# A change to a kernel

A Trainium2 kernel in raw Bass. Each change is traced through the code before it is run; then its result is given, and at the end why.

## The inputs

The reference program's inputs, by name, type and shape:

~~~text
L0_attn_x: float32 [4, 1024, 128]
L0_attn_wq: float32 [128, 128]
L0_attn_wk: float32 [128, 128]
L0_attn_wv: float32 [128, 128]
L0_attn_wo_w: float32 [128, 128]
L0_attn_wo_b: float32 [128]
L0_ffn_gate_w: float32 [128, 8]
L0_ffn_gate_b: float32 [8]
L0_ffn_w1: float32 [8, 128, 512]
L0_ffn_b1: float32 [8, 512]
L0_ffn_w2: float32 [8, 512, 128]
L0_ffn_b2: float32 [8, 128]
L1_attn_Wq: float32 [128, 128]
L1_attn_Wk: float32 [128, 128]
L1_attn_Wv: float32 [128, 128]
L1_attn_Wo: float32 [128, 128]
L1_ffn_w_gate: float32 [352, 128]
L1_ffn_w_up: float32 [352, 128]
L1_ffn_w_down: float32 [128, 352]
~~~

## The kernel

This version passes the check below. Parts that the changes do not touch are left out, as marked.

~~~python
import math
from contextlib import ExitStack
import concourse.bass as bass
from concourse import mybir
P = 128
HALF = 512
TH = HALF // P
DK = 8
G = 4
NG = 4
T = 8
NH = 2
E, FC = 8, 4
BLK = 16
FP4_STEPS = 12
STEPS = [[(0, g, qh, kt) for g in range(NG) for qh in range(NH) for kt in range(T)],
         [(1, g, qh, kt) for g in range(NG) for qh in range(NH) for kt in range(TH * (qh + 1))]]
QUADS = [[(layer, g, qt, kh) for g in range(NG) for qt in range(T)
          for kh in range(NH if layer == 0 else 1 + qt // TH)] for layer in range(2)]
QPG = [len(q) // NG for q in QUADS]
UNITS = [(e, th, fc) for e in range(E) for th in range(NH) for fc in range(FC)]
EARLY = QPG[0] + 3
class Plan:
    def __init__(self, a, b, ahead, quad_slots, lead=0, gap=0, unit_slots=0, ahead_at=0, free_at=0,
                 ffn_at=0, every=1):
        self.a, self.b, self.ahead, self.ffn_at, self.every = a, b, ahead, ffn_at, every
        self.place = [0, 0]
        self.slots = []
        steps = [None] * lead + (STEPS[0] if a else []) + (STEPS[1] if b else []) + [None] * gap
        for i, s in enumerate(steps):
            self.slot(i)["step"] = s
        quads = ((QUADS[0][EARLY:] if a else []) + (QUADS[1] if b else [])
                 + (QUADS[0][:EARLY] if ahead else []))
        assert len(quads) == len(quad_slots)
        if a:
            for u in range(len(UNITS)):
                i = u * unit_slots // len(UNITS)
                self.slot(i)["m1"].append(("unit", u))
                self.slot(i + 1)["y"] = u
        for q, i in zip(quads, quad_slots):
            self.slot(i)["quad"] = q
            layer, g, qt, kh = q
            if qt == T - 1 and kh == NH - 1:
                self.slot(i)["combine"] = (layer, g)
                self.put(i + 1, ("mtr", layer, g))
        n = None
        for i, s in enumerate(steps):
            if s is None:
                continue
            layer, g, qh, kt = s
            self.slot(i + 1)["pv"] = s
            if kt == (T if layer == 0 else TH * (qh + 1)) - 1:
                self.slot(i + 1)["out"] = (layer, g, qh)
                at = self.put(i + 2, ("fin", layer, g, qh))
                if g == NG - 1 and qh == NH - 1:
                    at = max(self.put(at + 1, ("of", layer, i_)) for i_ in range(NH))
                    for i_ in range(NH):
                        self.put(at + 1, ("fp", layer, i_))
        if b:
            self.prepare(1, 0, 0)
        if ahead:
            self.prepare(0, ahead_at, free_at)
        self.number()
    def slot(self, i):
        while len(self.slots) <= i:
            self.slots.append(dict(step=None, pv=None, out=None, quad=None, combine=None, y=None,
                                   m1=[], m2=[], dve=[], sp=[], small=[[] for _ in range(4)]))
        return self.slots[i]
    def put(self, i, event):
        while True:
            s = self.slot(i)
            if event[0] in ("fin", "mtr") or len(s["m1"]) + len(s["m2"]) < 2:
                s["m2"].append(event)
                return i
            i += 1
    def chain(self, layer, i, steps, every=1):
        place = max(self.place[layer], 4 * i)
        at = []
        for e in steps:
            self.slot(place // 4)["small"][place % 4].append(e)
            at.append(place // 4)
            place += every
        self.place[layer] = place
        return at
    def prepare(self, layer, at, free):
        i = self.chain(layer, at, [("stats", layer, t) for t in range(0, T, 2)] + [("means", layer, t) for t in range(0, T, TH)]
                       + [("var", layer)])[-1]
        self.slot(i)["dve"].append(("stat", layer))
        i = self.chain(layer, i + 1, [("norm", layer, t) for t in range(0, T, 2)])[-1]
        for h in range(NH):
            i = self.put(i + 1, ("xT", layer, h))
        first = i
        for q in range(2):
            for h in range(NH):
                for part in (("a", "b") if layer == 0 else ("",)):
                    i = self.put(i + self.every if part != "b" else i, ("pj", layer, q, h, part))
                self.slot(i + 1)["dve"].append(("parts", layer, q, h))
            self.slot(i + 2)["sp"].append(("store", layer, q))
            self.slot(max(i + 3, free))["sp"].append(("load", layer, q))
        if layer == 0:
            i = self.put(i + 1, ("lg",))
            at = self.chain(layer, i + 1, [("best", t) for t in range(0, T, 2)] + [("which", t) for t in range(0, T, 2)]
                            + [("diff",)])[-1]
            self.slot(at)["dve"].append(("gates",))
            at = self.chain(layer, at + 1, [("soft", 0), ("soft", 1), ("soft", 2), ("hits",), ("weigh",), ("cw",)])[-1]
            i2 = max(at, free + 4)
            for h in range(NH):
                i2 = self.put(i2 + 1, ("cT", h))
        i = max(i, free)
        for h in range(NH):
            i = self.put(i + 1, ("v", layer, h))
        if layer == 1:
            for h in range(NH):
                j = self.chain(layer, max(first, self.ffn_at), [("xq", h, k) for k in range(FP4_STEPS)])[-1]
                i = self.put(max(i, j) + 1, ("xqT", h))
            for t in range(T):
                i = self.put(i + 1, ("gu", t, 0))
                i = self.put(i + 1, ("gu", t, 1))
                at = self.chain(layer, i + 1, [("hq", t, k) for k in range(FP4_STEPS)], self.every)
                j = self.put(at[-1] + 1, ("turn", t))
                j = self.put(j + 1, ("down", t))
                i = max(i, at[3])
    def number(self):
        self.misc, self.steps, self.quads, self.outs, self.fins, self.mtrs = {}, {}, {}, {}, {}, {}
        self.combines, self.parts, self.masks, self.at = {}, {}, {}, {}
        for i, s in enumerate(self.slots):
            for e in s["m1"] + s["m2"] + s["dve"] + s["sp"]:
                self.at[e] = i
            for e in s["m1"] + s["m2"]:
                self.misc[e] = len(self.misc)
                if e[0] == "fin":
                    self.fins[e[1:]] = len(self.fins)
                if e[0] == "mtr":
                    self.mtrs[e[1:]] = len(self.mtrs)
            for d, key in ((self.steps, "step"), (self.quads, "quad"), (self.outs, "out"), (self.combines, "combine")):
                if s[key] is not None:
                    d[s[key]] = len(d)
            if s["step"] is not None and s["step"][0] == 1 and s["step"][3] // TH == s["step"][2]:
                self.masks[s["step"]] = len(self.masks)
            for e in s["dve"]:
                if e[0] == "parts":
                    self.parts[e[1:]] = len(self.parts)
MAIN = list(range(len(QUADS[0]) - EARLY + len(QUADS[1])))
PRE = Plan(False, False, True, quad_slots=list(range(22, 22 + EARLY)))
FIRST = Plan(True, False, True, quad_slots=MAIN[:len(QUADS[0]) - EARLY] + list(range(70, 70 + EARLY)), gap=34,
             unit_slots=78, ahead_at=30, free_at=65)
MID = Plan(True, True, True, quad_slots=MAIN + list(range(93, 93 + EARLY)), unit_slots=108, ahead_at=50, free_at=68,
           every=2)
NEAR = Plan(True, True, False, quad_slots=MAIN, unit_slots=108, every=2)
LAST = Plan(False, True, False, quad_slots=list(range(15, 15 + 48)), lead=30, ffn_at=9)
def two_layer_block(nc, x, wqa0, wqb0, wka0, wkb0, wv0, wo0, gate_w, gate_b, w1, b1, w2, b2wo,
                    wq1, wk1, wv1, wo1, wg, wu, wd, rope_c, rope_s, ident_d, diag_d, expert_d, out,
                    scratch):
    f32, bf16, u32 = mybir.dt.float32, mybir.dt.bfloat16, mybir.dt.uint32
    f32, bf16, u32 = mybir.dt.float32, mybir.dt.bfloat16, mybir.dt.uint32
    ALU, ACT, X = mybir.AluOpType, mybir.ActivationFunctionType, mybir.AxisListType.X
    B, S, D = x.shape
    H = NG * G
    F = w1.shape[2]
    F1 = wg.shape[0]
    FH = F1 // 2
    FC1 = -(-F1 // P)
    FL = F1 - (FC1 - 1) * P
    SCALE = 1.0 / math.sqrt(DK)
    EPS = 1e-5
    VW = 16
    OW = 32
    MROW = 6 * DK
    ROWS = MROW + 2
    NEG = -1e30
    ctx = ExitStack()
    with ctx:
        def sb(name, shape, dt=f32):
            return ctx.enter_context(nc.sbuf_tensor(name, shape, dt))
        def ps(name, width):
            return ctx.enter_context(nc.psum_tensor(name, [P, width], f32))
        batch_sems = []
        def sem(name, body=True):
            s = ctx.enter_context(nc.semaphore(name))
            if body:
                batch_sems.append(s)
            return s
        names = ["wqa0", "wqb0", "wka0", "wkb0", "wv0", "wo0", "wq1", "wk1", "wv1", "wo1"]
        W = {n: sb("s_" + n, [P, D]) for n in names}
        gw = sb("gw", [P, E])
        gb = sb("gb", [P, E])
        b1s = sb("b1s", [P, E * FC])
        b2s = sb("b2s", [E + 1, D])
        rc = sb("rc", [P, S])
        rs = sb("rs", [P, S])
        ident = sb("ident", [P, P])
        diag = sb("diag", [P, HALF])
        expert = sb("expert", [P, E])
        wgT = sb("wgT", [P, F1])
        wuT = sb("wuT", [P, F1])
# ... lines 196 to 210 left out
        rb = sb("rb", [P, 2, HALF])
        parts = sb("parts", [P, 2, 3, S], bf16)
        QX = [sb(f"QX{i}", [P, H // 2, S], bf16) for i in range(2)]
        KX = [sb(f"KX{i}", [P, H // 2, S], bf16) for i in range(2)]
        VX = [sb(f"VX{i}", [P, T, H * VW]) for i in range(2)]
        PR = sb("PR", [P, 2, G * HALF])
# ... lines 217 to 227 left out
        topi = sb("topi", [P, T, 8], u32)
        topf = sb("topf", [P, T, 2])
        dv = sb("dv", [P, T])
        ev = sb("ev", [P, T])
        ev1 = sb("ev1", [P, T])
        p1 = sb("p1", [P, T])
        p2 = sb("p2", [P, T])
        hit1 = sb("hit1", [P, T, E])
        hit2 = sb("hit2", [P, T, E])
        cw = sb("cw", [P, T, E])
        cw_n = sb("cw_n", [P, T, E + 1])
        cT = sb("cT", [E + 1, S])
        th = sb("th", [P, FH])
        hs = sb("hs", [P, F1])
        yq = sb("yq", [P, HALF])
        bq = sb("bq", [P, HALF])
        hq = sb("hq", [P, F1])
        NB = (2 * FC1 * D + F1) // BLK
        am = sb("am", [P, NB])
        sc = sb("sc", [P, NB])
        ri = sb("ri", [P, NB])
        xqT = sb("xqT", [P, S])
        hqT = sb("hqT", [P, FC1, P])
        pE = ps("pE", 2 * HALF)
        pM = ps("pM", 2 * HALF)
        pO = ps("pO", HALF)
        pX = [ps(f"pX{i}", HALF) for i in range(2)]
        pY = ps("pY", HALF)
        s_w = sem("s_w", False)
        s_clr = sem("s_clr", False)
        s_pre = sem("s_pre", False)
        s_wq = sem("s_wq", False)
        s_wt = sem("s_wt", False)
        s_we = sem("s_we", False)
        s_dve0 = sem("s_dve0", False)
        s_x = sem("s_x")
        s_xc = sem("s_xc")
        s_xa = sem("s_xa")
        s_ew = sem("s_ew")
        s_out = sem("s_out")
        s_var = sem("s_var")
        s_rstd = sem("s_rstd")
        s_xn = sem("s_xn")
        s_sum = sem("s_sum")
        s_hi = sem("s_hi")
        s_rem = sem("s_rem")
        s_mid = sem("s_mid")
        s_lo = sem("s_lo")
        s_scr = sem("s_scr")
        s_op = sem("s_op")
        s_dv = sem("s_dv")
        s_ev = sem("s_ev")
        s_cw = sem("s_cw")
        s_sc = sem("s_sc")
        s_ex = sem("s_ex")
        s_dm = sem("s_dm")
        s_pv = sem("s_pv")
        s_mx = sem("s_mx")
        s_mr = sem("s_mr")
        s_ng = sem("s_ng")
        s_row = sem("s_row")
        s_oT = sem("s_oT")
        s_mb = sem("s_mb")
        s_mf = [sem(f"s_mf{i}") for i in range(2)]
        s_hu = sem("s_hu")
        s_yf = sem("s_yf")
        s_th = sem("s_th")
        s_hq = sem("s_hq")
        s_xq = sem("s_xq")
        s_dve = sem("s_dve")
        def operand(t, h, lo, hi, rows):
            r = 64 * (h % 2)
            return t[r:r + rows, h // 2, lo:hi]
        x_v = x.rearrange("b (t p) d -> b p t d", p=P)
        out_v = out.rearrange("b (t p) d -> b p t d", p=P)
        set_rows = [[scratch[layer, q].rearrange("(p o) j r n -> o (j r) p n", o=2) for q in range(2)]
                    for layer in range(2)]
        PARTS = ((0, 0, 1, 1, 0, 2), (0, 1, 0, 1, 2, 0))
        o_up, o_dn, o_end = FC1 * D, 2 * FC1 * D, 2 * FC1 * D + F1
        PRf = PR[:, :, :].rearrange("p a n -> p (a n)")
        raw, raw_y, raw_b = PRf[:, 0:o_end], PRf[:, o_end:2 * o_end], PRf[:, 2 * o_end:3 * o_end]
        loads = [(W[n][:, :], a) for n, a in zip(names, (wqa0, wqb0, wka0, wkb0, wv0, wo0, wq1, wk1, wv1, wo1))]
        loads += [(gw[:, :], gate_w), (gb[:, :], gate_b), (b1s[:, :], b1), (b2s[:, :], b2wo),
                  (rc[:, :], rope_c), (rs[:, :], rope_s), (ident[:, :], ident_d),
                  (diag[:, :], diag_d), (expert[:, :], expert_d)]
        for o, w in ((0, wg), (o_up, wu)):
            for c in range(FC1):
                n = min(P, F1 - P * c)
                loads.append((raw[0:n, o + D * c:o + D * c + D], w[P * c:P * c + n, :]))
        loads.append((raw[:, o_dn:o_end], wd))
        def expert_load(e):
            return ((w1r[:, e % 2, :], w1[e]), (w2r[:, e % 2, :, :], w2[e].rearrange("(c p) d -> p c d", p=P)))
        loads += [*expert_load(0), *expert_load(1)]
        LOADED = 16 * len(loads)
        def copy(dst, src):
            return nc.scalar.activation(dst, src, ACT.Copy)
        def mm(dst, lhsT, rhs, start=True, stop=True, **kw):
            return nc.tensor.matmul(dst, lhsT, rhs, start=start, stop=stop, **kw)
        def turn(dst, src):
            return nc.tensor.transpose(dst, src, ident[0:src.shape[0], 0:src.shape[0]])
        v = nc.vector
        links, dve_sem = [0], [s_dve0]
        def link(ins):
            links[0] += 1
            ins.then_inc(dve_sem[0], 1)
            nc.vector.wait_ge(dve_sem[0], links[0])
        def fp4_step(k, src, y, bb, dd, n):
            nb = n // BLK
            K = 2.0 ** 22 + 1.0
            M = 1.5 * 2.0 ** 22
            blocks = lambda t: t.rearrange("p (n k) -> p n k", k=BLK)
            wide = lambda t: t[:, 0:nb].rearrange("p (n o) -> p n o", o=1).to_broadcast([P, nb, BLK])
            if k == 0:
                return v.tensor_reduce(am[:, 0:nb], blocks(src), axis=X, op=ALU.max, apply_absolute_value=True)
            if k == 1:
                return v.tensor_scalar(sc[:, 0:nb], am[:, 0:nb], 1.0 / 6.0, 1e-12, ALU.mult, ALU.max)
# ... lines 344 to 362 left out
        with nc.Block() as block:
            @block.sync
            def _(sp):
                sp.wait_ge(s_clr, 1)
                for dst, src in loads:
                    sp.dma_start(dst, src).then_inc(s_w, 16)
            @block.gpsimd
            def _(pool):
                nc.gpsimd.memset(raw, 0.0).then_inc(s_clr, 1)
                nc.gpsimd.memset(minus_half[:, :], -0.5).then_inc(s_pre, 1)
                nc.gpsimd.memset(cw_n[:, :, :], 1.0).then_inc(s_pre, 1)
                for i in range(2):
                    nc.gpsimd.memset(VX[i][:, :, :], 0.0).then_inc(s_pre, 1)
                    nc.gpsimd.memset(KX[i][:, :, :], 1.0).then_inc(s_pre, 1)
                nc.gpsimd.memset(mparts[1][:, :, :], NEG).then_inc(s_pre, 1)
                pool.wait_ge(s_pre, 7)
                for i in range(2):
                    ones = VX[i][:, :, :].rearrange("p t (h w) -> p (t h) w", w=VW)[:, :, DK:DK + 1]
                    nc.gpsimd.memset(ones, 1.0).then_inc(s_pre, 1)
            @block.scalar
            def _(act):
                act.wait_ge(s_wt, 1)
                copy(wgT[:, :], pE[:, 0:F1]).then_inc(s_we, 1)
                act.wait_ge(s_wt, 2)
                copy(wuT[:, :], pM[:, 0:F1]).then_inc(s_we, 1)
                act.wait_ge(s_wt, 3)
                copy(wdT[:, 0:FC1 - 1, :], pO[:, 0:(FC1 - 1) * P]).then_inc(s_we, 1)
                copy(wdT[0:FL, FC1 - 1, :], pO[0:FL, (FC1 - 1) * P:FC1 * P]).then_inc(s_we, 1)
                act.wait_ge(s_w, LOADED)
                act.wait_ge(s_pre, 9)
            @block.tensor
            def _(pe):
# ... lines 395 to 398 left out
                        n = min(P, F1 - P * c)
                        last = turn(dst[:, P * c:P * c + n], raw[0:n, o + D * c:o + D * c + D])
                    last.then_inc(s_wt, 1)
                for c in range(FC1):
                    n = min(P, F1 - P * c)
                    last = turn(pO[0:n, P * c:P * c + P], raw[:, o_dn + P * c:o_dn + P * c + n])
                last.then_inc(s_wt, 1)
                pe.wait_ge(s_we, 4)
                pe.wait_ge(s_pre, 9)
            @block.vector
            def _(dve):
                dve.wait_ge(s_w, LOADED)
                for k in range(FP4_STEPS - 1):
                    link(fp4_step(k, raw, raw_y, raw_b, raw, o_end))
                fp4_step(FP4_STEPS - 1, raw, raw_y, raw_b, raw, o_end).then_inc(s_wq, 1)
                dve.wait_ge(s_we, 4)
                link(v.memset(pO[:, :], 0.0))
                dve.wait_ge(s_pre, 9)
        def body(plan, x_next, out_prev):
            misc, fills = plan.misc, len(plan.misc)
            n_a = len(STEPS[0]) if plan.a else 0
            mx_a = len(QUADS[0]) - EARLY if plan.a else 0
            loaded = {layer: k + 1 for k, layer in enumerate([1] * plan.b + [0] * plan.ahead)}
            group = {}
            for k, key in enumerate(plan.mtrs):
                group[key] = k
            def filled(e):
                return misc[e] + 1
            def read(e):
                return s_mf[misc[e] % 2], misc[e] // 2 + 1
            def events(s):
                return [(misc[e], e) for e in s["m2"]]
            with nc.Block() as block:
                @block.sync
                def _(sp):
                    if plan.ahead:
                        if plan.a:
                            sp.wait_ge(s_xc, 1)
                        sp.dma_start(x_in[:, :, :], x_next).then_inc(s_x, 16)
                    for s in plan.slots:
                        for e in s["sp"]:
                            layer = e[1]
                            if e[0] == "store":
                                q = e[2]
                                for a, s_part in enumerate((s_hi, s_mid, s_lo)):
                                    sp.wait_ge(s_part, plan.parts[layer, q, NH - 1] + 1)
                                    for j in range(6):
                                        if PARTS[q][j] == a:
                                            sp.dma_start(scratch[layer, q, :, j], parts[:, q, a, :]).then_inc(s_scr, 16)
                            else:
                                q = e[2]
                                sp.wait_ge(s_scr, 96 * (2 * loaded[layer] - 1 + q))
                                if layer == 0 and plan.a:
                                    sp.wait_ge(s_sc, 4 * n_a)
                                    sp.wait_ge(s_mx, 4 * mx_a)
                                for o in range(2):
                                    sp.dma_start((QX, KX)[q][layer][64 * o:64 * o + MROW, :, :],
                                                 set_rows[layer][q][o]).then_inc(s_op, 16)
                        for k, e in events(s):
                            if e[0] == "mtr":
                                layer, g = e[1:]
                                sp.wait_ge(*read(e))
                                if layer == 0 and g == 0 and plan.a:
                                    sp.wait_ge(s_sc, 4 * n_a)
                                for j in range(G):
                                    h = G * g + j
                                    for a in range(2):
                                        r = 64 * (h % 2) + MROW + a
                                        sp.dma_start(QX[layer][r:r + 1, h // 2, :].rearrange("o (q n) -> o q n", n=P),
                                                     mT[T * j:T * j + T, a, :]).then_inc(s_row, 16)
                        if s["y"] is not None and (s["y"] + 1) % (NH * FC) == 0:
                            e = s["y"] // (NH * FC)
                            sp.wait_ge(s_hu, s["y"] + 1)
                            if e < E - 1:
                                sp.wait_ge(s_mb, filled(("unit", s["y"] + 1)))
                            for dst, src in expert_load((e + 2) % E):
                                sp.dma_start(dst, src).then_inc(s_ew, 16)
                    if plan.b:
                        sp.wait_ge(*read(max([("fp", 1, NH - 1), ("down", T - 1)], key=misc.get)))
                        sp.dma_start(out_prev, x_b[:, :, :]).then_inc(s_out, 16)
                        sp.wait_ge(s_out, 16)
                    if plan.a:
                        sp.wait_ge(s_ew, 32 * E)
                    sp.wait_ge(s_scr, 192 * len(loaded))
                    sp.wait_ge(s_op, 64 * len(loaded))
                    if group:
                        sp.wait_ge(s_row, 128 * len(group))
                @block.gpsimd
                def _(pool):
                    stats_done = 0
                    waiting = []
                    for i, s in enumerate(plan.slots):
                        for n, layer, q, h in waiting:
                            pool.wait_ge(s_mid, n + 1)
                            if layer == 1:
                                pool.wait_ge(*read(("pj", 1, q, h, "")))
                            nc.gpsimd.tensor_tensor(parts[:, q, 2, HALF * h:HALF * h + HALF], rb[:, n % 2, :],
                                                    parts[:, q, 1, HALF * h:HALF * h + HALF],
                                                    ALU.subtract).then_inc(s_lo, 1)
                        waiting = []
                        for e in s["dve"]:
                            if e[0] == "stat":
                                stats_done += 1
                                pool.wait_ge(s_var, stats_done)
                                nc.gpsimd.tensor_tensor(rstd[:, :], var[:, :], minus_half[:, :],
                                                        ALU.pow).then_inc(s_rstd, 1)
                            if e[0] == "parts":
                                _, layer, q, h = e
                                n = plan.parts[layer, q, h]
                                waiting.append((n, layer, q, h))
                                if layer == 0:
                                    pool.wait_ge(s_hi, n + 1)
                                    nc.gpsimd.tensor_tensor(rb[:, n % 2, :], ra[:, n % 2, :],
                                                            parts[:, q, 0, HALF * h:HALF * h + HALF],
                                                            ALU.subtract).then_inc(s_rem, 1)
                        for k, e in events(s):
                            if e[0] == "pj" and e[4] == "b":
                                n = plan.parts[e[1:4]]
                                pool.wait_ge(*read(e[:4] + ("a",)))
                                pool.wait_ge(*read(e))
                                nc.gpsimd.tensor_tensor(ra[:, n % 2, :], ra[:, n % 2, :], rb[:, n % 2, :],
                                                        ALU.add).then_inc(s_sum, 1)
                        if s["step"] in plan.masks:
                            layer, g, qh, kt = s["step"]
                            n = plan.steps[s["step"]]
                            off = P * (kt - TH * qh)
                            pool.wait_ge(s_ex, 4 * (n + 1))
                            blk = PR[:, n % 2, :].rearrange("p (j n) -> p j n", j=G)[:, :, off:off + P]
                            nc.gpsimd.affine_select(out=blk, in_=blk, compare_op=ALU.is_ge, fill=0.0, base=0,
                                                    pattern=[[0, G], [1, P]], channel_multiplier=-1).then_inc(s_dm, 1)
                @block.scalar
                def _(act):
                    if plan.a:
                        copy(xnT_a[:, :], xnT[:, :]).then_inc(s_xa, 1)
                    def exps(s, js):
                        if s["step"] is None:
                            return
                        layer, g, qh, kt = s["step"]
                        n = plan.steps[s["step"]]
                        off = 0 if layer == 0 else max(0, P * (kt - TH * qh))
                        if n >= 2:
                            act.wait_ge(s_pv, n - 1)
                        for j in js:
                            k = 4 * n + j
                            act.wait_ge(s_sc, k + 1)
                            bank = HALF * (k % 2)
                            nc.scalar.activation(PR[:, n % 2, HALF * j + off:HALF * j + HALF],
                                                 pE[:, bank + off:bank + HALF], ACT.Exp,
                                                 scale=SCALE).then_inc(s_ex, 1)
                    for i, s in enumerate(plan.slots):
                        exps(s, (0, 1))
                        for e in s["m1"]:
                            u = e[1]
                            ex, _, fc = UNITS[u]
                            k = misc[e]
                            act.wait_ge(s_mb, k + 1)
                            if u >= 2:
                                act.wait_ge(s_hu, u - 1)
                            nc.scalar.activation(hid[u % 2][:, :], pX[k % 2][:, :], ACT.Relu,
                                                 bias=b1s[:, FC * ex + fc:FC * ex + fc + 1]).then_inc(s_mf[k % 2], 1)
                        if s["out"] is not None:
                            k = plan.outs[s["out"]]
                            act.wait_ge(s_pv, plan.steps[s["pv"]] + 1)
                            if k >= 2:
                                act.wait_ge(s_mb, filled(("fin",) + list(plan.outs)[k - 2]))
                            copy(oT[k % 2][:, :], pO[:, :]).then_inc(s_oT, 1)
                        for e in s["dve"]:
                            if e[0] == "parts":
                                _, layer, q, h = e
                                n = plan.parts[layer, q, h]
                                half = slice(HALF * h, HALF * h + HALF)
                                if layer == 0:
                                    if plan.b:
                                        act.wait_ge(s_scr, 192)
                                    act.wait_ge(s_sum, n + 1 - (2 * NH if plan.b else 0))
                                    copy(parts[:, q, 0, half], ra[:, n % 2, :]).then_inc(s_hi, 1)
                                else:
                                    act.wait_ge(*read(("pj", 1, q, h, "")))
                                    copy(parts[:, q, 1, half], rb[:, n % 2, :]).then_inc(s_mid, 1)
                        exps(s, (2, 3))
                        for k, e in events(s):
                            if e[0] == "xT":
                                act.wait_ge(s_mb, k + 1)
                                copy(xnT[:, HALF * e[2]:HALF * e[2] + HALF], pX[k % 2][:, :]).then_inc(s_mf[k % 2], 1)
                            if e[0] == "pj" and e[1] == 1:
                                _, layer, q, h, _ = e
                                act.wait_ge(s_mb, k + 1)
                                copy(parts[:, q, 0, HALF * h:HALF * h + HALF], pX[k % 2][:, :]).then_inc(s_hi, 1)
                            if e[0] == "v":
                                act.wait_ge(s_mb, k + 1)
                                _, layer, h = e
                                if layer == 0 and plan.a:
                                    act.wait_ge(s_pv, n_a)
                                dst = VX[layer][:, TH * h:TH * h + TH, :].rearrange("p t (h w) -> p (t h) w", w=VW)
                                copy(dst[:, :, 0:DK], pX[k % 2][:, :].rearrange("p (u w) -> p u w", w=DK)).then_inc(s_mf[k % 2], 1)
                            if e[0] == "cT":
                                act.wait_ge(s_mb, k + 1)
                                copy(cT[:, HALF * e[1]:HALF * e[1] + HALF], pX[k % 2][0:E + 1, :]).then_inc(s_mf[k % 2], 1)
                            if e[0] == "xqT":
                                act.wait_ge(s_mb, k + 1)
                                copy(xqT[:, HALF * e[1]:HALF * e[1] + HALF], pX[k % 2][:, :]).then_inc(s_mf[k % 2], 1)
                            if e[0] == "gu":
                                act.wait_ge(s_mb, k + 1)
                                nc.scalar.activation(th[:, :], pX[k % 2][:, 0:FH], ACT.Tanh, scale=0.5).then_inc(s_th, 1)
                            if e[0] == "turn":
                                act.wait_ge(s_mb, k + 1)
                                copy(hqT[:, 0:FC1 - 1, :], pX[k % 2][:, 0:(FC1 - 1) * P])
                                copy(hqT[0:FL, FC1 - 1, :], pX[k % 2][0:FL, (FC1 - 1) * P:FC1 * P]).then_inc(s_mf[k % 2], 1)
                            if e[0] == "of":
                                act.wait_ge(s_mb, k + 1)
                                copy(ofT[:, HALF * e[2]:HALF * e[2] + HALF], pX[k % 2][:, :]).then_inc(s_mf[k % 2], 1)
                        for e in s["dve"]:
                            if e[0] == "parts" and e[1] == 0:
                                _, layer, q, h = e
                                n = plan.parts[layer, q, h]
                                act.wait_ge(s_rem, n + 1 - (2 * NH if plan.b else 0))
                                copy(parts[:, q, 1, HALF * h:HALF * h + HALF], rb[:, n % 2, :]).then_inc(s_mid, 1)
                            if e[0] == "gates":
                                act.wait_ge(s_dv, 1)
                                nc.scalar.activation(ev[:, :], dv[:, :], ACT.Exp).then_inc(s_ev, 1)
                @block.tensor
                def _(pe):
                    def score(s, j):
                        layer, g, qh, kt = s["step"]
                        n = plan.steps[s["step"]]
                        off = 0 if layer == 0 else max(0, P * (kt - TH * qh))
                        h, k = G * g + j, 4 * n + j
                        if k >= 2:
                            pe.wait_ge(s_ex, k - 1)
                        bank = HALF * (k % 2)
                        mm(pE[:, bank + off:bank + HALF], operand(KX[layer], h, P * kt, P * kt + P, ROWS),
                           operand(QX[layer], h, HALF * qh + off, HALF * qh + HALF, ROWS)).then_inc(s_sc, 1)
                    def quad_pair(s, pair):
# ... lines 632 to 635 left out
                        if pair == 0 and s["quad"] == QUADS[layer][0]:
                            pe.wait_ge(s_op, 64 * loaded[layer])
                        for j in (2 * pair, 2 * pair + 1):
                            k = 4 * i + j
                            if k >= 2:
                                pe.wait_ge(s_mr, k - 1)
                            h = G * g + j
                            w = HALF if layer == 0 else min(HALF, P * (qt + 1) - HALF * kh)
                            bank = HALF * (k % 2)
                            mm(pM[:, bank:bank + w], operand(QX[layer], h, P * qt, P * qt + P, MROW),
                               operand(KX[layer], h, HALF * kh, HALF * kh + w, MROW)).then_inc(s_mx, 1)
                    def project(k, w, h):
                        return mm(pX[k % 2][:, :], w[:, :], xnT[:, HALF * h:HALF * h + HALF])
                    normed = 0
                    for s in plan.slots:
# ... lines 651 to 672 left out
                        if s["pv"] is not None:
                            layer, g, qh, kt = s["pv"]
                            n = plan.steps[s["pv"]]
                            lastk = T - 1 if layer == 0 else TH * (qh + 1) - 1
                            off = 0 if layer == 0 else max(0, P * (kt - TH * qh))
                            pe.wait_ge(s_ex, 4 * (n + 1))
                            if s["pv"] in plan.masks:
# ... lines 680 to 682 left out
                            for j in range(G):
                                h = G * g + j
                                last = mm(pO[OW * j:OW * j + VW, off:HALF], VX[layer][:, kt, VW * h:VW * h + VW],
                                          PR[:, n % 2, HALF * j + off:HALF * j + HALF],
                                          start=kt == 0, stop=kt == lastk, skip_group_check=True)
                            last.then_inc(s_pv, 1)
                        if s["step"] is not None:
# ... lines 690 to 692 left out
                        if s["y"] is not None:
# ... lines 694 to 698 left out
                            for t in range(TH):
                                last = mm(pY[:, P * t:P * t + P], hid[u % 2][:, P * t:P * t + P], w2r[:, ex % 2, fc, :],
                                          start=fc == 0 and t == 0, stop=fc == FC - 1, skip_group_check=True)
                            last.then_inc(s_hu, 1)
                        for k, e in events(s):
                            if k >= 2:
                                pe.wait_ge(s_mf[k % 2], k // 2)
                            if e[0] in ("pj", "v", "lg"):
                                for h in range(NH) if e[0] == "lg" else [e[3 if e[0] == "pj" else 2]]:
                                    pe.wait_ge(*read(("xT", 0 if e[0] == "lg" else e[1], h)))
                            elif e[0] != "xT" and k >= 1:
                                pe.wait_ge(s_mf[(k - 1) % 2], (k + 1) // 2)
                            if e[0] == "xT":
                                for t in range(TH):
                                    normed += 1
                                    pe.wait_ge(s_xn, normed)
                                    last = turn(pX[k % 2][:, P * t:P * t + P], xn[:, TH * e[2] + t, :])
                            if e[0] == "pj":
                                _, layer, q, h, part = e
                                last = project(k, W["w" + "qk"[q] + part + str(layer)], h)
                            if e[0] == "lg":
                                for t in range(T):
# ... lines 721 to 771 left out
                def _(dve):
# ... lines 773 to 779 left out
                    def maxima(s, js):
# ... lines 781 to 783 left out
                        for j in js:
                            k = 4 * plan.quads[s["quad"]] + j
                            w = HALF if layer == 0 else min(HALF, P * (qt + 1) - HALF * kh)
                            dst = mparts[layer][:, T * j + qt, kh:kh + 1]
                            bank = HALF * (k % 2)
# ... lines 789 to 791 left out
                            if layer == 0 or P * (qt + 1) > HALF * (kh + 1):
                                v.tensor_reduce(dst, pM[:, bank:bank + w], axis=X, op=ALU.max).then_inc(s_mr, 1)
                            else:
                                v.tensor_tensor_reduce(out=junk[k % 2][:, 0:w], in0=pM[:, bank:bank + w],
                                                       in1=diag[:, HALF - w:HALF], scale=1.0, scalar=NEG,
                                                       op0=ALU.add, op1=ALU.max, accum_out=dst).then_inc(s_mr, 1)
                    def flat(t, i):
                        return t[:, TH * i:TH * i + TH, :].rearrange("p t d -> p (t d)")
                    def own():
                        if links[0]:
                            dve.wait_ge(s_dve, links[0])
                    def count(ins):
                        links[0] += 1
                        ins.then_inc(s_dve, 1)
                    def small_step(e):
# ... lines 807 to 821 left out
                        if kind == "norm":
                            dve.wait_ge(s_rstd, loaded[e[1]])
                            if e[1] == 0 and t0 == 0 and plan.b:
                                dve.wait_ge(s_mb, filled(("xqT", NH - 1)))
# ... lines 826 to 863 left out
                        if kind == "xq":
# ... lines 865 to 871 left out
                            if k == FP4_STEPS - 1:
                                ins.then_inc(s_xq, 1)
                            else:
                                count(ins)
                        if kind == "hq":
# ... lines 877 to 881 left out
                            if k == FP4_STEPS - 1:
                                ins.then_inc(s_hq, 1)
                            else:
                                count(ins)
                    for s in plan.slots:
# ... lines 887 to 893 left out
                        if s["combine"] is not None:
                            dve.wait_ge(s_mr, 4 * (plan.quads[s["quad"]] + 1))
                            v.tensor_reduce(mneg[:, :], mparts[s["combine"][0]][:, :, :], axis=X, op=ALU.max,
                                            negate=True).then_inc(s_ng, 1)
                            dve.wait_ge(s_ng, plan.combines[s["combine"]] + 1)
                        if s["y"] is not None and s["y"] % FC == FC - 1:
# ... lines 900 to 908 left out
                        for k, e in events(s):
                            if e[0] == "pj":
                                _, layer, q, h, part = e
                                n = plan.parts[layer, q, h]
                                half = slice(HALF * h, HALF * h + HALF)
                                dve.wait_ge(s_mb, k + 1)
                                if n >= 2:
                                    dve.wait_ge(s_lo, n - 1)
                                if part == "a":
                                    v.tensor_tensor(ra[:, n % 2, :], pX[k % 2][:, :], rc[:, half], ALU.mult).then_inc(s_mf[k % 2], 1)
                                elif part == "b":
                                    v.tensor_tensor(rb[:, n % 2, :], pX[k % 2][:, :], rs[:, half], ALU.mult).then_inc(s_mf[k % 2], 1)
                                else:
                                    dve.wait_ge(s_hi, n + 1)
                                    v.tensor_tensor(rb[:, n % 2, :], pX[k % 2][:, :], parts[:, q, 0, half],
                                                    ALU.subtract).then_inc(s_mf[k % 2], 1)
                            if e[0] == "lg":
# ... lines 926 to 965 left out
        def tokens(view, b):
            return view[bass.ds(b, 1)].rearrange("o p t d -> (o p) t d")
        body(PRE, x_v[0], None)
        body(FIRST, x_v[1], None)
        with nc.Fori(0, B - 2) as b:
            body(MID, tokens(x_v[2:B], b), tokens(out_v, b))
        body(NEAR, None, out_v[B - 2])
        body(LAST, None, out_v[B - 1])
def kernel(**inputs):
# ... lines 975 to 978 left out
    D, S, E = 128, 1024, 8
# ... lines 980 to 1008 left out
    for name, v in arrays.items():
        v = arrays[name] = np.ascontiguousarray(v)
        args.append(nc.dram_tensor("in_" + name, v.shape, mybir.dt.from_np(v.dtype), kind="ExternalInput").ap())
    out = nc.dram_tensor("out_0", a["L0_attn_x"].shape, mybir.dt.float32, kind="ExternalOutput").ap()
    scratch = nc.dram_tensor("scratch", (2, 2, 16, 6, 8, S), mybir.dt.bfloat16, kind="Internal").ap()
    two_layer_block(nc, *args, out, scratch)
    r = run_bass_kernel_spmd(nc, [{"in_" + k: v for k, v in arrays.items()}], core_ids=[0])
    return r.results[0]["out_0"]
~~~

## The check

Each version is built for the chip and then run in the instruction-level simulator with its race detector on. The run must end, and the outputs must be finite and agree with the reference within bounds. A version can fail by a data race, a semaphore race, a deadlock, NaN or inf, wrong values, a read of memory that it has not written, or a refusal by the build. The simulator fills memory that was never written with NaN and refuses most reads of bytes that still belong to an earlier tile.

## Change 1, to the kernel above

~~~diff
--- before.py
+++ after.py
@@ -144,7 +144,7 @@
 PRE = Plan(False, False, True, quad_slots=list(range(22, 22 + EARLY)))
 FIRST = Plan(True, False, True, quad_slots=MAIN[:len(QUADS[0]) - EARLY] + list(range(70, 70 + EARLY)), gap=34,
              unit_slots=78, ahead_at=30, free_at=65)
-MID = Plan(True, True, True, quad_slots=MAIN + list(range(93, 93 + EARLY)), unit_slots=108, ahead_at=50, free_at=68,
+MID = Plan(True, True, True, quad_slots=MAIN + list(range(93, 93 + EARLY)), unit_slots=108, ahead_at=40, free_at=68,
            every=2)
 NEAR = Plan(True, True, False, quad_slots=MAIN, unit_slots=108, every=2)
 LAST = Plan(False, True, False, quad_slots=list(range(15, 15 + 48)), lead=30, ffn_at=9)
~~~

### Trace

1. The only hunk changes `MID`: `ahead_at=50` becomes 40. `free_at=68`, `every=2`, `unit_slots` and the quad slots stay. It moves slot positions from `self.prepare(0, 40, 68)` in the `Fori` body: small steps on x_in, var, rstd, xn; events xT, pj, lg, cT, v on banks pX[0/1]; parts/ra/rb/xnT; semaphores s_mb, s_mf, s_hi, s_mid, s_lo, s_sum, s_rem, s_scr, s_op. No shape or allocation changes.

2. Layer 1 by hand, ignoring small shifts from `put`. Stats, means and var are 7 places, slots 0-1; norm is slot 2; xT 3, 4; pj 6, 8, 10, 12; v 13, 14. xq takes places 16-27 and 28-39, slots 4-9. xqT falls near 15, 16. Each hq chain takes 24 places, six slots: t=0 in 19-24, t=7 in 61-66, with turn and down one and two slots later.

3. New layer 0: places 160-166, slots 40-41; `("stat", 0)` at 41; norm at 42; xT near 43, 44; pj pairs near 46, 48, 50, 52; stores near 50 and 54; lg after 53; cw near 58. Formerly everything stood ten slots later. Loads now stand at `max(i + 3, free)` = 68.

4. Can norm overwrite xn too early, or stall for ever? DVE waits `s_mb >= filled(("xqT", NH - 1))`. That fill sits near slot 16, its xq producers in slots 4-9, all before slot 42 in DVE order. No cycle, and the fill orders the overwrite.

5. Is x_in ready? Its DMA is issued at body start after `s_xc`, incrementing s_x by 16. The wait before stats is in omitted lines. It is a semaphore question rather than a slot question, and FIRST already starts at slot 30. Nothing printed makes slot 50 special.

6. xnT is overwritten by ACT's xT copy near 43. Layer 1 readers pj and v are PE instructions up to 14, and the copy waits `s_mb >= k + 1`, a completion increment of a later PE matmul; matmuls complete in program order. Units use xnT_a, copied at the start on ACT.

7. parts is shared. Layer 1 stores give 12 DMAs, 192. ACT waits `s_scr, 192` before layer 0's first hi copy; those stores are near slots 10 and 14, so this is satisfiable. Mid waits s_rem, lo waits s_mid, so all follow hi. Layer 0 stores cannot supply the 192 because they need that hi.

8. ra/rb: layer 1 has n=0..3, layer 0 n=4..7. For n=4 DVE waits s_lo 3, meaning n=2 is finished. The last a/b read is waited on by Pool before s_sum 1, and ACT waits `n + 1 - 4` = 1. At n=7 the values are s_lo 6 and s_sum 4. Pool's lo for n=5 runs one slot after its parts event, before the pj of n=7 two pj steps later.

9. Crowding: near 46-53 there are gu, turn, down, units and fin as well. Layer 1 is placed first, so layer 0's events are pushed later. `put` scans upward from the previous result, so a precedes b, and parts goes to b's slot + 1. Numbers come from `number()` afterwards; each fill of bank k%2 waits `s_mf[k % 2] >= k // 2`. Mixed reader engines are thereby ordered on each s_mf.

10. Could load q=0 waiting 288 be met by q=1's store increments? Both stores (total 384) now certainly precede slot 68 on SP. The Trainium skill warns that DMAs in flight sharing a semaphore can fill a count early. Before the change the stores were near 60 and 64, so both also preceded slot 68; the ambiguity is not created by the move. FIRST has the same layout, stores near slots 36-40, waits 96 and 192 at 65. An objection by the detector would arise there, so this is residual hardware risk rather than a new failure.

11. QX/KX[0] loads wait s_sc 256 and s_mx 180 (45 quads, slots 0-44). VX[0] waits s_pv 64. SP reaches the earlier stores before mtr(1,0) near 57; their producers are slots 47-54, with no mask waits until step 64, so no SP cycle appears.

12. Gates: cw_n is written near 58 instead of 68, while units consume weights until 108. Both dates lie inside that span, so the consumer must use the separate cw; its copy is not shown. cT now comes behind `max(at, free + 4)` = 72, after fp(0) near 68. DVE's small-step own-waits are partly omitted; layer 0 and hq already overlapped in 50-66.

13. Riskiest move is norm over xn and parts over layer 1's stores; the xqT wait and `s_scr, 192` close them. No failure follows from the printed lines; the omitted small_step waits leave some doubt. The forecast is a pass.

Verdict before the run: it passes the check (chance of passing: 86 in 100).

### Result

The version failed with a semaphore race.

~~~text
SemaphoreRace: SP (I-5080) waits for semaphore $120 s_scr >= 288, which can be met by SP (I-5048) (incremented it to 208), SP (I-5049) (incremented it to 224), SP (I-5050) (incremented it to 240), SP (I-5052) (incremented it to 256), SP (I-5053) (incremented it to 272), SP (I-5055) (incremented it to 288) and also by SP (I-5066) (incremented it to 304), SP (I-5067) (incremented it to 320), SP (I-5068) (incremented it to 336), SP (I-5070) (incremented it to 352), SP (I-5071) (incremented it to 368), SP (I-5073) (incremented it to 384): on hardware the wait may pass after either.
~~~

## Trying a fix

Step 10 of the trace found this fault and waved it off: 288 is load (0, 0), 208 to 288 are store (0, 0), and 304 to 384 store (0, 1), now issued ahead of the wait. Each `q` needs its own semaphore; waiting for both stores would deadlock `PRE`, where load 0 precedes store 1.

~~~diff
--- before.py
+++ after.py
@@ -274,5 +274,5 @@
         s_mid = sem("s_mid")
         s_lo = sem("s_lo")
-        s_scr = sem("s_scr")
+        s_scr = [sem(f"s_scr{i}") for i in range(2)]
         s_op = sem("s_op")
         s_dv = sem("s_dv")
@@ -445,8 +445,8 @@
                                     for j in range(6):
                                         if PARTS[q][j] == a:
-                                            sp.dma_start(scratch[layer, q, :, j], parts[:, q, a, :]).then_inc(s_scr, 16)
+                                            sp.dma_start(scratch[layer, q, :, j], parts[:, q, a, :]).then_inc(s_scr[q], 16)
                             else:
                                 q = e[2]
-                                sp.wait_ge(s_scr, 96 * (2 * loaded[layer] - 1 + q))
+                                sp.wait_ge(s_scr[q], 96 * loaded[layer])
                                 if layer == 0 and plan.a:
                                     sp.wait_ge(s_sc, 4 * n_a)
@@ -480,5 +480,6 @@
                     if plan.a:
                         sp.wait_ge(s_ew, 32 * E)
-                    sp.wait_ge(s_scr, 192 * len(loaded))
+                    for q in range(2):
+                        sp.wait_ge(s_scr[q], 96 * len(loaded))
                     sp.wait_ge(s_op, 64 * len(loaded))
                     if group:
@@ -570,5 +571,6 @@
                                 if layer == 0:
                                     if plan.b:
-                                        act.wait_ge(s_scr, 192)
+                                        act.wait_ge(s_scr[0], 96)
+                                        act.wait_ge(s_scr[1], 96)
                                     act.wait_ge(s_sum, n + 1 - (2 * NH if plan.b else 0))
                                     copy(parts[:, q, 0, half], ra[:, n % 2, :]).then_inc(s_hi, 1)
~~~

Load (0, q) in `MID` waits for 192 on its own semaphore, which only the six stores of each layer for that `q` raise. Layer 0's six follow ACT's two waits for 96, so no uncounted increment races, and every end count is 96 per layer. One more semaphore is used, cleared likely through `batch_sems`. The remaining risks are a left-out line that names `s_scr` and a second fault from the earlier slots in left-out small steps. Chance of passing: 84 in 100.

The patched version passed the check.

The run confirms that one semaphore for each `q` cures the fault; the patched version was not run on a chip. It keeps `ahead_at=40`, adds no order between the two stores and gives up no overlap, only one more semaphore. The same edit covers the loads of `PRE` and `FIRST`. The try's "Each `q` needs its own semaphore" is too strict: a completion wait for the first store before the second is issued would also make the count exact. That `batch_sems` clears the new semaphore was a guess at left-out lines.

## Why change 1 failed

A wait for at least a count is safe if every increment that it did not count is ordered after the wait or after the counted ones. The message names the increments of the q=1 store as meeting neither condition, and the Trainium skill's DMA page warns that DMAs in flight on one semaphore can fill the count early. With 50, crowding in `put` moved the q=1 store behind the load. On a chip the load could read stale scratch (not run).

The trace in hindsight. Step 10 reached the right pair and then dismissed it: "Before the change the stores were near 60 and 64, so both also preceded slot 68". Those slots ignored the two-event limit in `put`, as did step 3's "Formerly everything stood ten slots later", from which they come. From about slot 53 to 66 there is room for 28 events. Units, gu, turn, down, fin and mtr take roughly 20, leaving fewer than the ten that the xT and pj events need. Placing every event by `put` gives the q=1 store slot 75 with `ahead_at=50` and slot 63 with 40, while the q=0 load stays at 68. Step 9 named this crowding, but its effect was never counted. The same omission makes other placements wrong: step 3 puts the new stores near 50 and 54, but they fall at 55 and 63. The second is therefore after mtr(1,0) at 57, against step 11, and step 12's cw is near 68, not 58.

The step also set aside the skill's warning as "residual hardware risk", although the checker's message reports exactly that case. Novelty did not matter: a wait for 288 after 384 had been issued is ambiguous by itself when nothing orders the two groups.

The appeal to `FIRST` is not explained by the message. Its stores fall at slots 40 and 45, so its q=0 load at 65 also follows both with a wait for 96, yet no report names it. That silence is no proof of safety on a chip. Step 13 then left `s_scr` at the loads out of the risks.

To carry over. When a schedule constant moves DMA stores relative to a pinned load, count, at each wait on their shared semaphore, the increments that are not ordered after that wait. If the wait asks for only part of them while all can still be in flight and nothing orders the rest after the counted ones, it can pass early.
